# A change to a kernel

A Trainium2 kernel in Tile for eight cores. Each change is traced through the code before it is run; then its result is given, and at the end why.

## The inputs

From the reference program:

~~~python
kernel_name = 'mk_seq_postln_d2_jaxref_r4_6b682e'
~~~

The reference program's inputs, by name, type and shape, before any split over the cores:

~~~text
L0_attn_x: bfloat16 [8, 1024, 256]
L0_attn_qkv_weight: bfloat16 [768, 256]
L0_attn_proj_weight: bfloat16 [256, 256]
L0_attn_proj_bias: bfloat16 [256]
L0_ffn_router_w: bfloat16 [8, 256]
L0_ffn_router_b: bfloat16 [8]
L0_ffn_experts_inter: bfloat16 [7, 256, 1024]
L0_ffn_experts_out: bfloat16 [7, 1024, 256]
L1_attn_W_q: bfloat16 [256, 256]
L1_attn_W_k: bfloat16 [256, 256]
L1_attn_W_v: bfloat16 [256, 256]
L1_attn_b_q: bfloat16 [256]
L1_attn_b_k: bfloat16 [256]
L1_attn_b_v: bfloat16 [256]
L1_ffn_gate: bfloat16 [8, 256]
L1_ffn_corr_bias: bfloat16 [8]
L1_ffn_w1: bfloat16 [8, 128, 128]
L1_ffn_w2: bfloat16 [8, 128, 128]
L1_ffn_fc1_w: bfloat16 [128, 256]
L1_ffn_fc2_w: bfloat16 [256, 128]
L1_ffn_up_w: bfloat16 [1024, 256]
L1_ffn_down_w: bfloat16 [256, 1024]
~~~

## The kernel

This version passes the check below.

~~~python
from contextlib import ExitStack
import numpy as np
import ml_dtypes
import concourse.bass as bass
from concourse import mybir
from concourse.kernels.custom_comms.mesh import tile_mesh_allgather_device, tile_mesh_alltoall_device
from concourse.replica_groups import get_cc_xor_peer_info
GROUPS = [list(range(8))]
F = mybir.ActivationFunctionType
A = mybir.AluOpType
X = mybir.AxisListType.X
F32, BF, F16 = mybir.dt.float32, mybir.dt.bfloat16, mybir.dt.float16
U32 = mybir.dt.uint32
E = mybir.EngineType
CH = ((0, 1), (1, 1), (2, 2), (4, 2), (6, 1), (7, 1))
S = 160
NS = 7 * S
NK = (NS + 127) // 128
CAP = 1024.0
def input_shard_spec():
    return {}
def _consts():
    eye = np.eye(128)
    tri = np.triu(np.ones((128, 128)), 1)
    ones = np.ones((128, 128))
    blk = np.kron(np.eye(16), np.ones((8, 8)))
    blk16 = np.kron(np.eye(16), np.ones((8, 1)))
    iota = np.tile(np.arange(S)[None, :], (128, 1))
    slot = np.full((128, NK), -5.0)
    for k in range(NK):
        for p in range(128):
            s = k * 128 + p
            if s < NS:
                slot[p, k] = s % S
    i8 = np.tile(np.arange(8)[None, :], (128, 1))
    c16 = np.concatenate([eye, tri, ones, iota], 1).astype(np.float16)
    cb = np.concatenate([eye, ones], 1).astype(ml_dtypes.bfloat16)
    c32 = np.concatenate([blk, blk16, slot, i8, np.full((128, 1), 1e-5), np.full((128, 1), 1e-15 / 1024), np.ones((128, 1))], 1).astype(np.float32)
    lt = (np.arange(8)[None, :] < np.arange(8)[:, None]).astype(np.float32)
    return c16, cb, c32, lt
def kernel(tc, ins, outs):
    nc = tc.nc
    c16n, cbn, c32n, ltn = _consts()
    c16d, cbd, c32d, ltd = (nc.inline_tensor(a, name=n) for a, n in ((c16n, "k16"), (cbn, "kbf"), (c32n, "k32"), (ltn, "klt")))
    out = outs[0]
    with (
        tc.sbuf_pool(name="sb", bufs=1) as sb,
        tc.sbuf_pool(name="wk", bufs=2) as wk,
        ExitStack() as late,
        tc.tile_pool(name="dr", bufs=1, space=bass.MemoryType.DRAM) as dr,
        tc.manual_schedule(engines={E.SP}),
        ExitStack() as man,
    ):
        moe, att, psA = ExitStack(), ExitStack(), ExitStack()
        mp = moe.enter_context(tc.sbuf_pool(name="mp", bufs=1))
        x1p = moe.enter_context(tc.sbuf_pool(name="x1p", bufs=1))
        ap = att.enter_context(tc.sbuf_pool(name="ap", bufs=1))
        ps = [psA.enter_context(tc.psum_pool(name="psA", bufs=1))]
        nmm = [8]
        def mm512():
            return ps[0].tile([128, 512], F32, name="mm", bufs=nmm[0])
        def tr16(dt):
            return mm512()[:].bitcast(dt)
        cnt = [0]
        def ev(eng, o, i, func=F.Copy):
            if eng == "a":
                nc.scalar.activation(o, i, func)
            elif func == F.Relu:
                nc.vector.tensor_scalar(o, i, 0.0, None, op0=A.max)
            else:
                nc.vector.tensor_copy(o, i)
        def evac(o, i, func=F.Copy):
            cnt[0] += 1
            ev("a" if cnt[0] % 2 else "v", o, i, func)
        c16 = sb.tile([128, c16n.shape[1]], F16, name="c16")
        cb = sb.tile([128, cbn.shape[1]], BF, name="cb")
        c32 = sb.tile([128, c32n.shape[1]], F32, name="c32")
        lt = sb.tile([128, 8], F32, name="lt")
        eye16, tri16, ones16, iota16 = (c16[:, a:b] for a, b in ((0, 128), (128, 256), (256, 384), (384, 384 + S)))
        eyeb, onesb = cb[:, 0:128], cb[:, 128:256]
        blk, blk16, slotc, i8c = (c32[:, a:b] for a, b in ((0, 128), (128, 144), (144, 144 + NK), (144 + NK, 152 + NK)))
        epsc = c32[:, 152 + NK : 153 + NK]
        epsd = c32[:, 153 + NK : 154 + NK]
        onec = c32[:, 154 + NK : 155 + NK]
        x = ins["L0_attn_x"]
        qkvw = ap.tile([128, 6, 256], BF, name="qkvw")
        qsrc = ins["L0_attn_qkv_weight"].rearrange("(a p) c -> p a c", p=128)
        nc.scalar.dma_start(out=qkvw[:, 2:6], in_=qsrc[:, 2:6])
        nc.sync.dma_start(out=cb[:], in_=cbd[:, :])
        nc.scalar.preload_act_table_set("natural_log_exp_and_others")
        pid = nc.sync.partition_id()
        xb = ap.tile([128, 8, 256], BF, name="xb")
        xsrc = x[bass.ds(pid, 1)].rearrange("o (p t) c -> p (o t) c", t=8)
        for h in range(2):
            nc.sync.dma_start(out=xb[:, 4 * h : 4 * h + 4], in_=xsrc[:, 4 * h : 4 * h + 4])
        xi = sb.tile([128, 8, 256], BF, name="xi")
        xis = x.rearrange("b (j r) c -> j r b c", r=8)[:, bass.ds(pid, 1)].rearrange("j o b c -> j (o b) c")
        nc.scalar.dma_start(out=qkvw[:, 0:2], in_=qsrc[:, 0:2])
        for h in range(2):
            nc.sync.dma_start(out=xi[:, 4 * h : 4 * h + 4], in_=xis[:, 4 * h : 4 * h + 4])
        nc.sync.dma_start(out=c32[:], in_=c32d[:, :])
        nc.sync.dma_start(out=c16[:], in_=c16d[:, :])
        nc.sync.dma_start(out=lt[:], in_=ltd[bass.ds(pid, 1), :].to_broadcast([128, 8]))
        def load(name, shape, src, pool=None):
            t = (pool or sb).tile(shape, BF, name=name)
            nc.sync.dma_start(out=t[:], in_=src[:] if not isinstance(src, bass.AP) else src)
            return t
        projw = load("projw", [128, 2, 256], ins["L0_attn_proj_weight"].rearrange("(a p) c -> p a c", p=128))
        pb = load("pb", [1, 256], ins["L0_attn_proj_bias"].rearrange("(o c) -> o c", o=1))
        rw = load("rw", [8, 256], ins["L0_ffn_router_w"])
        rb = load("rb", [1, 8], ins["L0_ffn_router_b"].rearrange("(o c) -> o c", o=1))
        wi, wo = [], []
        def load_expert(e):
            wi.append(load(f"wi{e}", [128, 2, 1024], ins["L0_ffn_experts_inter"][e].rearrange("(a p) i -> p a i", p=128), mp))
            wo.append(load(f"wo{e}", [128, 8, 256], ins["L0_ffn_experts_out"][e].rearrange("(a p) c -> p a c", p=128), mp))
        load_expert(0)
        def transposes(dst3, blocks, ident, dt, eng=None):
            P = blocks[0].shape[0]
            t = tr16(dt)
            v = t[:, 0 : len(blocks) * P].rearrange("p (n q) -> p n q", q=P)
            for n, b in enumerate(blocks):
                nc.tensor.transpose(v[:, n, :], b, ident)
            (evac if eng is None else (lambda o, i: ev(eng, o, i)))(dst3, v)
        wqkvT = ap.tile([128, 2, 6, 128], BF, name="wqkvT")
        xbT = ap.tile([128, 2, 8, 128], BF, name="xbT")
        xiT = ap.tile([128, 2, 8, 128], BF, name="xiT")
        for c in range(2):
            transposes(wqkvT[:, c, 2:6], [qkvw[:, a, c * 128 : c * 128 + 128] for a in range(2, 6)], eyeb, BF)
        kk = ap.tile([128, 8, 256], BF, name="kk")
        vv = ap.tile([128, 8, 2, 130], BF, name="vv")
        nc.gpsimd.memset(vv[:, :, :, 128:130], 1.0)
        for h in range(2):
            for c in range(2):
                transposes(xbT[:, c, 4 * h : 4 * h + 4], [xb[:, t, c * 128 : c * 128 + 128] for t in range(4 * h, 4 * h + 4)], eyeb, BF)
        vkp = [mm512() for i in range(2)]
        def vk_acc(t):
            for i in range(2):
                nc.tensor.matmul(vkp[i][:, 0:129], lhsT=kk[:, t, i * 128 : i * 128 + 128], rhs=vv[:, t, i, 0:129], start=(t == 0), stop=(t == 7))
        for t in range(8):
            p = mm512()
            for c in range(2):
                nc.tensor.matmul(p[:], lhsT=xbT[:, c, t], rhs=wqkvT[:, c, 2:6].rearrange("p a q -> p (a q)"), start=(c == 0), stop=(c == 1))
            ev("av"[t % 2], kk[:, t], p[:, 0:256], F.Relu)
            ev("av"[t % 2], vv[:, t, :, 0:128], p[:, 256:512].rearrange("p (i q) -> p i q", i=2), F.Relu)
            if t > 1:
                vk_acc(t - 2)
        vk_acc(6)
        vk_acc(7)
        pay = ap.tile([128, 2, 9], F32, name="pay")
        for i in range(2):
            vm = wk.tile([128, 128], F32, name="vm")
            nc.vector.scalar_tensor_tensor(vm[:], vkp[i][:, 0:128], 1.0 / 1024, blk, op0=A.mult, op1=A.mult)
            nc.vector.reduce_sum(pay[:, i, 0:8], vm[:].rearrange("p (h e) -> p e h", e=8), axis=X)
            nc.vector.tensor_scalar(pay[:, i, 8:9], vkp[i][:, 128:129], 1.0 / 1024, None, op0=A.mult)
        vka = ap.tile([128, 16, 9], F32, name="vka")
        tile_mesh_allgather_device(tc, vka[:].rearrange("p (r i) f -> p r (i f)", r=8), pay[:].rearrange("p i f -> p (i f)"), "R p f -> S p R f", replica_groups=GROUPS)
        hold = sb.tile([1, 8], F32, name="hold")
        nc.sync.dma_start(out=hold[:], in_=vka[0:1, 0, 0:8])
        wq = load("wq", [128, 2, 256], ins["L1_attn_W_q"].rearrange("(a p) c -> p a c", p=128))
        wk_ = load("wk_", [128, 2, 256], ins["L1_attn_W_k"].rearrange("(a p) c -> p a c", p=128))
        wv = load("wv", [128, 2, 256], ins["L1_attn_W_v"].rearrange("(a p) c -> p a c", p=128))
        bq = load("bq", [128, 2], ins["L1_attn_b_q"].rearrange("(a p) -> p a", p=128))
        gate = load("gate", [8, 256], ins["L1_ffn_gate"])
        up = load("up", [128, 8, 256], ins["L1_ffn_up_w"].rearrange("(a p) c -> p a c", p=128))
        fc1 = load("fc1", [128, 256], ins["L1_ffn_fc1_w"])
        fc2 = load("fc2", [128, 2, 128], ins["L1_ffn_fc2_w"].rearrange("(a p) l -> p a l", p=128))
        w1 = load("w1", [128, 8, 128], ins["L1_ffn_w1"].rearrange("e i l -> i e l"))
        load_expert(1)
        w2 = load("w2", [128, 8, 128], ins["L1_ffn_w2"].rearrange("e l i -> l e i"))
        down = load("down", [128, 2, 1024], ins["L1_ffn_down_w"].rearrange("(a p) s -> p a s", p=128))
        for e in range(2, 4):
            load_expert(e)
        bv = load("bv", [128, 256], ins["L1_attn_b_v"].rearrange("(o c) -> o c", o=1).to_broadcast([128, 256]))
        cbias = load("cbias", [128, 8], ins["L1_ffn_corr_bias"].rearrange("(o c) -> o c", o=1).to_broadcast([128, 8]))
        for c in range(2):
            transposes(wqkvT[:, c, 0:2], [qkvw[:, a, c * 128 : c * 128 + 128] for a in range(2)], eyeb, BF)
        qT = ap.tile([128, 2, 8, 128], BF, name="qT")
        for h in range(2):
            for c in range(2):
                transposes(xiT[:, c, 4 * h : 4 * h + 4], [xi[:, t, c * 128 : c * 128 + 128] for t in range(4 * h, 4 * h + 4)], eyeb, BF, "a")
        for h in range(2):
            for i in range(2):
                p = mm512()
                for c in range(2):
                    nc.tensor.matmul(p[:], lhsT=wqkvT[:, c, i], rhs=xiT[:, c, 4 * h : 4 * h + 4].rearrange("p a q -> p (a q)"), start=(c == 0), stop=(c == 1))
                ev("a", qT[:, i, 4 * h : 4 * h + 4].rearrange("p a q -> p (a q)"), p[:], F.Relu)
        projT = sb.tile([128, 2, 2, 128], BF, name="projT")
        for c in range(2):
            transposes(projT[:, c], [projw[:, a, c * 128 : c * 128 + 128] for a in range(2)], eyeb, BF, "a")
        rwT = sb.tile([128, 2, 8], BF, name="rwT")
        transposes(rwT[:], [rw[:, c * 128 : c * 128 + 128] for c in range(2)], eyeb[0:8, 0:8], BF, "a")
        vkx = ap.tile([128, 16, 144], F16, name="vkx")
        blk_h = blk16.unsqueeze(1).to_broadcast([128, 16, 16])
        nc.gpsimd.tensor_tensor(vkx[:, :, 128:144], blk_h, vka[:, :, 8:9].to_broadcast([128, 16, 16]), op=A.mult)
        for h in range(4):
            r = slice(4 * h, 4 * h + 4)
            nc.vector.tensor_tensor(
                vkx[:, r, 0:128].rearrange("p r (h e) -> p r h e", e=8),
                vka[:, r, 0:8].unsqueeze(2).to_broadcast([128, 4, 16, 8]),
                blk16.unsqueeze(1).unsqueeze(3).to_broadcast([128, 4, 16, 8]),
                op=A.mult,
            )
        def ln_stats(src, mv):
            st = wk.tile([128, 6], F32, name="st", bufs=4)
            nc.vector.bn_stats(st[:], src)
            nc.vector.bn_aggr(mv, st[:])
        def ln_rstd(mv, n):
            l = wk.tile([128, 8], F32, name="lnl", bufs=4)
            nc.scalar.activation(l[:, 0:n], mv[:, :, 1], F.Ln, bias=epsc)
            nc.scalar.activation(mv[:, :, 1], l[:, 0:n], F.Exp, scale=-0.5)
        def ln_mul(mv):
            nc.vector.scalar_tensor_tensor(mv[:, :, 0], mv[:, :, 0], -1.0, mv[:, :, 1], op0=A.mult, op1=A.mult)
        def ln_fin(mv, n, mid=None):
            ln_rstd(mv, n)
            if mid is not None:
                mid()
            ln_mul(mv)
        def ln_apply(eng, dst, src, mv):
            if eng == "a":
                nc.scalar.activation(dst, src, F.Identity, bias=mv[:, 0:1], scale=mv[:, 1:2])
            else:
                nc.vector.tensor_scalar(dst, src, mv[:, 1:2], mv[:, 0:1], op0=A.mult, op1=A.add)
        pi = ap.tile([128, 8, 256], F16, name="pi")
        rec = ap.tile([128, 8, 32], F32, name="rec")
        lnd = ap.tile([128, 8, 32], F32, name="lnd")
        x1 = sb.tile([128, 8, 256], F16, name="x1")
        piT = ap.tile([128, 2, 8, 128], F16, name="piT")
        mv1 = sb.tile([128, 8, 2], F32, name="mv1")
        x1T = x1p.tile([128, 2, 8, 128], F16, name="x1T")
        lg = sb.tile([128, 8, 8], F32, name="lg")
        v8 = sb.tile([128, 8, 8], F32, name="v8")
        ix8 = sb.tile([128, 8, 8], U32, name="ix8")
        pps = {}
        def l0_a(g):
            ps_ = []
            for b in (2 * g, 2 * g + 1):
                p = mm512()
                for i in range(2):
                    nc.tensor.matmul(p[:, i * 144 : i * 144 + 144], lhsT=qT[:, i, b], rhs=vkx[:, 2 * b + i], start=True, stop=True)
                ps_.append((b, p[:, 0:288].rearrange("p (i n) -> p i n", i=2)))
            for b, pv in ps_:
                nc.scalar.activation(lnd[:, b].rearrange("p (i n) -> p i n", i=2), pv[:, :, 128:144], F.Ln, bias=epsd)
            nc.scalar.activation(rec[:, 2 * g : 2 * g + 2], lnd[:, 2 * g : 2 * g + 2], F.Exp, scale=-1.0)
            for b, pv in ps_:
                nc.vector.tensor_tensor(
                    pi[:, b].rearrange("p (i h e) -> p i h e", i=2, e=8),
                    pv[:, :, 0:128].rearrange("p i (h e) -> p i h e", e=8),
                    rec[:, b].rearrange("p (i h) -> p i h", i=2).unsqueeze(3).to_broadcast([128, 2, 16, 8]),
                    op=A.mult,
                )
        def pair_T(dst, src, g, eng):
            t = tr16(F16)
            v = t[:, 0:512].rearrange("p (c b q) -> p c b q", c=2, b=2)
            for b in range(2):
                for c in range(2):
                    nc.tensor.transpose(v[:, c, b], src[:, 2 * g + b, c * 128 : c * 128 + 128], eye16)
            ev(eng, dst[:, :, 2 * g : 2 * g + 2], v)
        def l0_c(g):
            pps[g] = []
            for b in (2 * g, 2 * g + 1):
                p = mm512()
                for c in range(2):
                    nc.tensor.matmul(p[:, 0:256], lhsT=piT[:, c, b], rhs=projT[:, c].rearrange("p a q -> p (a q)"), start=(c == 0), stop=False)
                nc.tensor.matmul(p[:, 0:256], lhsT=onesb[0:1, :], rhs=pb[:], start=False, stop=False)
                nc.tensor.matmul(p[:, 0:256], lhsT=eyeb, rhs=xi[:, b], start=False, stop=True)
                pps[g].append((b, p))
            sts = [wk.tile([128, 6], F32, name="st", bufs=4) for k in range(2)]
            for st, (b, p) in zip(sts, pps[g]):
                nc.vector.bn_stats(st[:], p[:, 0:256])
            for st, (b, p) in zip(sts, pps[g]):
                nc.vector.bn_aggr(mv1[:, b], st[:])
            ln_rstd(mv1[:, 2 * g : 2 * g + 2], 2)
        def l0_d(g):
            ln_mul(mv1[:, 2 * g : 2 * g + 2])
            for b, p in pps[g]:
                ln_apply("a", x1[:, b], p[:, 0:256], mv1[:, b])
        def l0_f(g):
            p = mm512()
            for k in range(2):
                b = 2 * g + k
                for c in range(2):
                    nc.tensor.matmul(p[:, k * 8 : k * 8 + 8], lhsT=x1T[:, c, b], rhs=rwT[:, c], start=(c == 0), stop=False)
                nc.tensor.matmul(p[:, k * 8 : k * 8 + 8], lhsT=onesb[0:1, :], rhs=rb[:], start=False, stop=True)
            nc.vector.tensor_copy(lg[:, 2 * g : 2 * g + 2].rearrange("p a b -> p (a b)"), p[:, 0:16])
            for b in (2 * g, 2 * g + 1):
                nc.vector.max(v8[:, b], lg[:, b])
            for b in (2 * g, 2 * g + 1):
                nc.vector.max_index(ix8[:, b], v8[:, b], lg[:, b])
        man.enter_context(tc.manual_schedule(engines={E.PE, E.Activation, E.DVE}))
        wqT = sb.tile([128, 2, 2, 128], BF, name="wqT")
        wkT = sb.tile([128, 2, 2, 128], BF, name="wkT")
        def prep_qk():
            for c in range(2):
                transposes(wqT[:, c], [wq[:, a, c * 128 : c * 128 + 128] for a in range(2)], eyeb, BF, "a")
                transposes(wkT[:, c], [wk_[:, a, c * 128 : c * 128 + 128] for a in range(2)], eyeb, BF, "a")
        M = sb.tile([128, 2, 256], F16, name="M")
        u = sb.tile([128, 2], F32, name="u")
        def prep_M():
            for a in range(2):
                p = mm512()
                for c in range(2):
                    nc.tensor.matmul(p[:, 0:256], lhsT=wqT[:, c, a], rhs=wkT[:, c].rearrange("p a q -> p (a q)"), start=(c == 0), stop=(c == 1))
                nc.scalar.activation(M[:, a], p[:, 0:256], F.Copy, scale=1.0 / 16)
                p = mm512()
                for c in range(2):
                    nc.tensor.matmul(p[:, 0:1], lhsT=wkT[:, c, a], rhs=bq[:, c : c + 1], start=(c == 0), stop=(c == 1))
                nc.scalar.activation(u[:, a : a + 1], p[:, 0:1], F.Copy, scale=1.0 / 16)
        gateT = sb.tile([128, 2, 8], BF, name="gateT")
        w1T = sb.tile([128, 8, 128], BF, name="w1T")
        w2T = sb.tile([128, 8, 128], BF, name="w2T")
        fc1T = sb.tile([128, 2, 128], BF, name="fc1T")
        fc2T = sb.tile([128, 2, 128], BF, name="fc2T")
        upT = sb.tile([128, 2, 8, 128], BF, name="upT")
        downT = sb.tile([128, 8, 2, 128], BF, name="downT")
        fills = [
            prep_qk,
            lambda: transposes(gateT[:], [gate[:, c * 128 : c * 128 + 128] for c in range(2)], eyeb[0:8, 0:8], BF, "a"),
            lambda: transposes(fc1T[:], [fc1[:, c * 128 : c * 128 + 128] for c in range(2)], eyeb, BF, "a"),
            lambda: transposes(fc2T[:], [fc2[:, a] for a in range(2)], eyeb, BF, "a"),
            lambda: transposes(upT[:, 0], [up[:, a, 0:128] for a in range(8)], eyeb, BF, "a"),
            lambda: transposes(upT[:, 1], [up[:, a, 128:256] for a in range(8)], eyeb, BF, "a"),
            lambda: transposes(w1T[:], [w1[:, e] for e in range(8)], eyeb, BF, "a"),
            lambda: transposes(w2T[:], [w2[:, e] for e in range(8)], eyeb, BF, "a"),
            lambda: transposes(downT[:, 0:4].rearrange("p k a q -> p (k a) q"), [down[:, a, k * 128 : k * 128 + 128] for k in range(4) for a in range(2)], eyeb, BF, "a"),
            lambda: transposes(downT[:, 4:8].rearrange("p k a q -> p (k a) q"), [down[:, a, k * 128 : k * 128 + 128] for k in range(4, 8) for a in range(2)], eyeb, BF, "a"),
        ]
        def fill(n=1):
            for f in fills[:n]:
                f()
            del fills[:n]
        stages = dict(
            A=l0_a,
            B=lambda g: pair_T(piT, pi, g, "a"),
            C=l0_c,
            D=l0_d,
            E=lambda g: pair_T(x1T, x1, g, "v"),
            F=l0_f,
            W=lambda g: fill(),
        )
        for step in "A0 A1 A2 B0 A3 B1 C0 B2 C1 D0 B3 C2 E0 D1 C3 F0 E1 D2 F1 E2 D3 F2 E3 F3".split():
            stages[step[0]](int(step[1]))
        att.close()
        gp = moe.enter_context(tc.sbuf_pool(name="gp", bufs=1, reuse_waits="tile"))
        B88 = [128, 8, 8]
        sh = sb.tile(B88, F32, name="sh")
        nc.vector.tensor_tensor(sh[:], lg[:], v8[:, :, 0:1].to_broadcast(B88), op=A.subtract)
        ex = sb.tile(B88, F32, name="ex")
        nc.scalar.activation(ex[:], sh[:], F.Exp)
        fill(6)
        i8b = i8c.unsqueeze(1).to_broadcast(B88)
        m0 = sb.tile(B88, F32, name="m0")
        nc.vector.tensor_tensor(m0[:], i8b, ix8[:, :, 0:1].to_broadcast(B88), op=A.is_equal)
        m1 = sb.tile(B88, F32, name="m1")
        nc.vector.tensor_tensor(m1[:], i8b, ix8[:, :, 1:2].to_broadcast(B88), op=A.is_equal)
        nc.vector.tensor_tensor(m0[:], m0[:], m1[:], op=A.add)
        nc.vector.tensor_tensor(m0[:], m0[:], ex[:], op=A.mult)
        mk = sb.tile(B88, F16, name="mk")
        nc.vector.tensor_scalar(mk[:], m0[:], 0.0, None, op0=A.is_gt)
        sm = sb.tile([128, 8], F32, name="sm")
        nc.vector.reduce_sum(sm[:], ex[:], axis=X)
        rs = sb.tile([128, 8], F32, name="rs")
        nc.vector.reciprocal(rs[:], sm[:])
        ws = sb.tile(B88, F32, name="ws")
        nc.vector.tensor_tensor(ws[:], m0[:], rs[:].unsqueeze(2).to_broadcast(B88), op=A.mult)
        mka = sb.tile([128, 8, 64], F16, name="mka")
        tile_mesh_allgather_device(tc, mka[:], mk[:].rearrange("p a b -> p (a b)"), "R p f -> S p R f", replica_groups=GROUPS)
        nc.sync.dma_start(out=hold[:], in_=mka[0:1, 0, 0:16].bitcast(F32))
        for e in range(4, 7):
            load_expert(e)
        def prefix(p, m3, extra):
            nc.tensor.matmul(p[:, 0:64], lhsT=tri16, rhs=m3.rearrange("p a b -> p (a b)"), start=True, stop=False)
            for b in range(7):
                nc.tensor.matmul(
                    p[:, 8 * (b + 1) : 64], lhsT=ones16, rhs=m3[:, b : b + 1].to_broadcast([128, 7 - b, 8]), start=False, stop=(b == 6 and extra is None)
                )
            if extra is not None:
                nc.tensor.matmul(p[:, 0:64], lhsT=eye16, rhs=extra.rearrange("p a b -> p (a b)"), start=False, stop=True)
        lrp = mm512()
        prefix(lrp, mk[:], None)
        lr = sb.tile(B88, F32, name="lr")
        lrp3 = lrp[:, 0:64].rearrange("p (a b) -> p a b", b=8)
        nc.vector.scalar_tensor_tensor(lr[:], lrp3, 1.0, mk[:], op0=A.add, op1=A.mult)
        nc.vector.tensor_scalar(lr[:], lr[:], -1.0, None, op0=A.add)
        nw = sb.tile([128, 8], F32, name="nw")
        G = gp.tile([128, 8, NS], F16, name="G")
        xgT = gp.tile([128, 2, NS], F16, name="xgT")
        def build_G(e):
            for b in range(8):
                nc.vector.tensor_scalar(
                    G[:, b, e * S : e * S + S], iota16, lr[:, b, e : e + 1], ws[:, b, e : e + 1], op0=A.is_equal, op1=A.mult
                )
        def gather(e):
            p = mm512()
            for c in range(2):
                for b in range(8):
                    nc.tensor.matmul(p[:, c * S : c * S + S], lhsT=x1[:, b, c * 128 : c * 128 + 128], rhs=G[:, b, e * S : e * S + S], start=(b == 0), stop=(b == 7))
            ev("a", xgT[:, :, e * S : e * S + S], p[:, 0 : 2 * S].rearrange("p (c s) -> p c s", c=2))
        x1n = gp.tile([128, 8, 256], F16, name="x1n")
        wov = sb.tile([128, 8, 7], F32, name="wov")
        lrk = sb.tile(B88, F16, name="lrk")
        ovm = sb.tile([128, 8, 7], F16, name="ovm")
        ovi = sb.tile([1, 8], mybir.dt.int32, name="ovi")
        def r2(b):
            return G[:, b, 512:1024].bitcast(F32)
        def extra(e):
            for h in range(2):
                for i in range(8):
                    p = mm512()
                    for c in range(2):
                        nc.tensor.matmul(p[:], lhsT=wi[e][:, c, i * 128 : i * 128 + 128], rhs=x1T[:, c, 4 * h : 4 * h + 4].rearrange("p a q -> p (a q)"), start=(c == 0), stop=(c == 1))
                    ev("v", G[:, i, 0:512], p[:], F.Relu)
                for b in range(4 * h, 4 * h + 4):
                    p = mm512()
                    for i in range(8):
                        q = b % 4 * 128
                        nc.tensor.matmul(p[:, 0:256], lhsT=G[:, i, q : q + 128], rhs=wo[e][:, i], start=(i == 0), stop=(i == 7))
                    nc.vector.scalar_tensor_tensor(r2(b), p[:, 0:256], wov[:, b, e : e + 1], r2(b), op0=A.mult, op1=A.add)
        msum = sb.tile(B88, F16, name="msum")
        msl = sb.tile(B88, F16, name="msl")
        mkl = sb.tile([128, 8, 64], F16, name="mkl")
        def positions():
            nc.vector.tensor_tensor(mkl[:], mka[:], lt[:].unsqueeze(2).to_broadcast([128, 8, 64]), op=A.mult)
            with nc.allow_low_precision("counts up to 8 are exact"):
                nc.vector.reduce_sum(msum[:].rearrange("p a b -> p (a b)"), mka[:].rearrange("p r f -> p f r"), axis=X)
                nc.vector.reduce_sum(msl[:].rearrange("p a b -> p (a b)"), mkl[:].rearrange("p r f -> p f r"), axis=X)
        def positions_b():
            posp = mm512()
            prefix(posp, msum[:], msl[:])
            kp = sb.tile(B88, F32, name="kp")
            nc.vector.scalar_tensor_tensor(kp[:], posp[:, 0:64].rearrange("p (a b) -> p a b", b=8), CAP, mk[:], op0=A.is_lt, op1=A.mult)
            nc.vector.scalar_tensor_tensor(kp[:], lr[:], 1.0, kp[:], op0=A.add, op1=A.mult)
            nc.vector.tensor_scalar(lrk[:], kp[:], -1.0, None, op0=A.add)
            nc.vector.tensor_scalar(nw[:], ws[:, :, 7], 1.0, None, op0=A.add)
            for b in range(8):
                nc.gpsimd.tensor_scalar(x1n[:, b], x1[:, b], nw[:, b : b + 1], None, op0=A.mult)
            nc.vector.scalar_tensor_tensor(wov[:], lrk[:, :, 0:7], float(S), ws[:, :, 0:7], op0=A.is_ge, op1=A.mult)
            nc.vector.tensor_scalar(ovm[:], wov[:], 0.0, None, op0=A.is_gt)
        def positions_c():
            tp = tr16(F16)
            nc.tensor.transpose(tp[0:64, 0:128], lrk[:].rearrange("p a b -> p (a b)"), eye16)
            lrT = sb.tile([64, 128], F16, name="lrT")
            nc.vector.tensor_copy(lrT[:], tp[0:64, 0:128])
            lrd = dr.tile([8, 8, 128], F16, name="lrd")
            nc.sync.dma_start(out=lrd[:].rearrange("e b j -> b e j"), in_=lrT[:])
            nc.gpsimd.memset(GT[:, NK - 1], -1.0)
            for e in range(7):
                s = e * S
                while s < e * S + S:
                    k, p0 = divmod(s, 128)
                    n = min(128 - p0, e * S + S - s)
                    nc.sync.dma_start(out=GT[p0 : p0 + n, k], in_=lrd[e].rearrange("b j -> (b j)").unsqueeze(0).to_broadcast([n, 1024]))
                    s += n
        def overflow():
            op_ = mm512()
            nc.tensor.matmul(op_[0:1, 0:56], lhsT=ones16[:, 0:1], rhs=ovm[:].rearrange("p a b -> p (a b)"), start=True, stop=True)
            ove = sb.tile([1, 8], F32, name="ove")
            nc.vector.reduce_sum(ove[:, 0:7], op_[0:1, 0:56].rearrange("p (a b) -> p b a", b=7), axis=X)
            nc.vector.reduce_sum(ove[:, 7:8], ove[:, 0:7], axis=X)
            nc.vector.tensor_scalar(ove[:], ove[:], 1.0, None, op0=A.min)
            nc.vector.tensor_copy(ovi[:], ove[:])
        GT = gp.tile([128, NK, 1024], F16, name="GT")
        oT = gp.tile([128, 2, NK * 128], F16, name="oT")
        nc.gpsimd.memset(oT[:, :, NS:], 0.0)
        og = gp.tile([128, NK, 2, 128], F16, name="og")
        hTs = {}
        def exp_up(e):
            hT = wk.tile([128, 8, S], F16, name="hT", bufs=3)
            for n_, g in enumerate(((0, 1, 2), (3, 4, 5), (6, 7))):
                p = mm512()
                for n, i in enumerate(g):
                    for c in range(2):
                        nc.tensor.matmul(p[:, n * S : n * S + S], lhsT=wi[e][:, c, i * 128 : i * 128 + 128], rhs=xgT[:, c, e * S : e * S + S], start=(c == 0), stop=(c == 1))
                ev("a", hT[:, g[0] : g[-1] + 1].rearrange("p a s -> p (a s)"), p[:, 0 : len(g) * S], F.Relu)
            hTs[e] = hT
        def exp_down(e):
            p = mm512()
            for c in range(2):
                for i in range(8):
                    nc.tensor.matmul(p[:, c * S : c * S + S], lhsT=wo[e][:, i, c * 128 : c * 128 + 128], rhs=hTs[e][:, i], start=(i == 0), stop=(i == 7))
            ev("a", oT[:, :, e * S : e * S + S], p[:, 0 : 2 * S].rearrange("p (c s) -> p c s", c=2))
        def ogt(k0, k1):
            transposes(og[:, k0:k1].rearrange("p k c q -> p (k c) q"), [oT[:, c, k * 128 : k * 128 + 128] for k in range(k0, k1) for c in range(2)], eye16, F16)
        build_G(0)
        gather(0)
        build_G(1)
        fill(1)
        prep_M()
        gather(1)
        busy = (E.PE, E.DVE)
        exp_up(0)
        for e in range(1, 7):
            if e + 1 < 7:
                build_G(e + 1)
                gather(e + 1)
            if e == 1:
                positions()
            if e == 2:
                positions_b()
            if e == 3:
                positions_c()
            if e == 4:
                overflow()
            exp_up(e)
            exp_down(e - 1)
            if e >= 5:
                for k in (3 * e - 15, 3 * e - 14, 3 * e - 13):
                    nc.vector.tensor_scalar(GT[:, k], GT[:, k], slotc[:, k : k + 1], None, op0=A.is_equal)
            if e == 5:
                ogt(0, 4)
        exp_down(6)
        for k in range(6, NK):
            nc.vector.tensor_scalar(GT[:, k], GT[:, k], slotc[:, k : k + 1], None, op0=A.is_equal)
        ogt(4, 7)
        ogt(7, 9)
        x2 = sb.tile([128, 8, 256], F16, name="x2")
        mv2 = sb.tile([128, 8, 2], F32, name="mv2")
        pend = None
        for b in range(8):
            p = mm512()
            for k in range(NK):
                nc.tensor.matmul(p[:, 0:256], lhsT=GT[:, k, b * 128 : b * 128 + 128], rhs=og[:, k].rearrange("p c q -> p (c q)"), start=(k == 0), stop=(k == NK - 1))
            nc.vector.tensor_tensor(r2(b), x1n[:, b], p[:, 0:256], op=A.add)
            ln_stats(r2(b), mv2[:, b])
            if pend is not None:
                ln_mul(mv2[:, pend : pend + 2])
                for k in (pend, pend + 1):
                    ln_apply("a", x2[:, k], r2(k), mv2[:, k])
                pend = None
            if b % 2:
                ln_rstd(mv2[:, b - 1 : b + 1], 2)
                pend = b - 1
        ln_mul(mv2[:, 6:8])
        for k in (6, 7):
            ln_apply("a", x2[:, k], r2(k), mv2[:, k])
        fill(3)
        over = nc.values_load(ovi[0:1, 7:8], engines=busy, min_val=0, max_val=1)
        for arm in tc.Switch({g: over for g in busy}, n=2):
            if arm:
                for e in range(7):
                    one = nc.values_load(ovi[0:1, e : e + 1], engines=busy, min_val=0, max_val=1)
                    for inner in tc.Switch({g: one for g in busy}, n=2):
                        if inner:
                            extra(e)
                for b in range(8):
                    ln_stats(r2(b), mv2[:, b])
                nc.vector.tensor_scalar(mv2[:, :, 1], mv2[:, :, 1], 1e-5, -0.5, op0=A.add, op1=A.pow)
                for b in range(8):
                    nc.vector.tensor_scalar(x2[:, b], r2(b), mv2[:, b, 0:1], mv2[:, b, 1:2], op0=A.subtract, op1=A.mult)
        xa = sb.tile([128, 8, 256], F16, name="xa")
        tile_mesh_alltoall_device(tc, xa[:], x2[:], replica_groups=GROUPS)
        moe.close()
        psA.close()
        fp = late.enter_context(tc.sbuf_pool(name="fp", bufs=1, reuse_waits="tile"))
        psB = late
        ps[0] = psB.enter_context(tc.psum_pool(name="psB", bufs=1, reuse_waits="tile"))
        every = [fp.tile([128, 7, n, 256], BF, name=f"every{g}") for g, (t0, n) in enumerate(CH)]
        nmm[0] = 4
        xaT = fp.tile([128, 2, 8, 128], F16, name="xaT")
        for h in range(2):
            for c in range(2):
                transposes(xaT[:, c, 4 * h : 4 * h + 4], [xa[:, t, c * 128 : c * 128 + 128] for t in range(4 * h, 4 * h + 4)], eye16, F16, "av"[c])
        def half(t3, c, h):
            return t3[:, c, 4 * h : 4 * h + 4].rearrange("p a q -> p (a q)")
        def big():
            return ps[0].tile([128, 1024], F32, name="S", bufs=2)
        gT = fp.tile([128, 2, 8, 128], F16, name="gT")
        def make_g(h):
            for a in range(2):
                p = mm512()
                for c in range(2):
                    nc.tensor.matmul(p[:], lhsT=M[:, c, a * 128 : a * 128 + 128], rhs=half(xaT, c, h), start=(c == 0), stop=(c == 1))
                if a:
                    nc.vector.tensor_scalar(half(gT, a, h), p[:], u[:, a : a + 1], None, op0=A.add)
                else:
                    nc.scalar.activation(half(gT, a, h), p[:], F.Identity, bias=u[:, a : a + 1])
        xav = fp.tile([128, 8, 256], F32, name="xav")
        for t in range(8):
            nc.gpsimd.tensor_tensor(xav[:, t], xa[:, t], bv[:], op=A.add)
        V = fp.tile([128, 8, 256], F16, name="V")
        x3 = fp.tile([128, 8, 256], F16, name="x3")
        x3T = fp.tile([128, 2, 8, 128], F16, name="x3T")
        mv3 = sb.tile([128, 8, 2], F32, name="mv3")
        st3 = {}
        def att_S(t):
            p = big()
            for h in range(2):
                for c in range(2):
                    nc.tensor.matmul(p[:, h * 512 : h * 512 + 512], lhsT=gT[:, c, t], rhs=half(xaT, c, h), start=(c == 0), stop=(c == 1))
            mx = wk.tile([128, 1], F32, name="mx", bufs=4)
            st3[t] = (p, mx)
        def att_M(t):
            p, mx = st3[t]
            nc.vector.reduce_max(mx[:], p[:], axis=X, negate=True)
        def att_E(t):
            p, mx = st3[t]
            P = fp.tile([128, 8, 128], F16, name="P", bufs=3)
            rsum = wk.tile([128, 1], F32, name="rsum", bufs=4)
            nc.scalar.activation(P[:].rearrange("p a q -> p (a q)"), p[:], F.Exp, bias=mx[:], accum_out=rsum[:])
            st3[t] = [P, rsum]
        def att_T(t):
            tt = tr16(F16)
            v = tt.rearrange("p (n q) -> p n q", q=128)
            for k in range(8):
                nc.tensor.transpose(v[:, k], st3[t][0][:, k], eye16)
            st3[t].append(v)
        def att_P(t):
            PT = fp.tile([128, 8, 128], F16, name="PT", bufs=2)
            ev("a", PT[:], st3[t][2])
            st3[t] = [PT, st3[t][1]]
        def att_V(t):
            PT, rsum = st3[t]
            rinv = wk.tile([128, 1], F32, name="rinv", bufs=4)
            nc.vector.reciprocal(rinv[:], rsum[:])
            p = mm512()
            for k in range(8):
                nc.tensor.matmul(p[:, 0:256], lhsT=PT[:, k], rhs=V[:, k], start=(k == 0), stop=(k == 7))
            r = wk.tile([128, 256], F32, name="r", bufs=4)
            nc.vector.scalar_tensor_tensor(r[:], p[:, 0:256], rinv[:], xav[:, t], op0=A.mult, op1=A.add)
            st3[t] = r
        def att_B(t):
            st = wk.tile([128, 6], F32, name="st", bufs=4)
            nc.vector.bn_stats(st[:], st3[t][:])
            return st
        def att_A(t):
            nc.vector.bn_aggr(mv3[:, t], att_B(t)[:])
        def att_L(t):
            l = wk.tile([128, 1], F32, name="l3", bufs=4)
            nc.scalar.activation(l[:], mv3[:, t, 1:2], F.Ln, bias=epsc)
            nc.scalar.activation(l[:], l[:], F.Exp, scale=-0.5)
            nc.gpsimd.tensor_scalar(x3[:, t], st3[t][:], mv3[:, t, 0:1], l[:], op0=A.subtract, op1=A.mult)
        def att_X(t):
            transposes(x3T[:, :, t], [x3[:, t, c * 128 : c * 128 + 128] for c in range(2)], eye16, F16, "v")
        def make_V(t):
            p = mm512()
            for k in range(2):
                for c in range(2):
                    nc.tensor.matmul(p[:, k * 256 : k * 256 + 256], lhsT=xaT[:, c, t + k], rhs=wv[:, c], start=(c == 0), stop=(c == 1))
            ev("a", V[:, t : t + 2].rearrange("p a q -> p (a q)"), p[:])
        wdB = [fp.tile([128, 8, 512], F16, name=f"wdB{h}") for h in range(2)]
        def gate_steps(h):
            B4 = [128, 4, 8]
            V_ = nc.vector
            def tile_(n, shape, dt=F32):
                return wk.tile(shape, dt, name=n, bufs=2)
            p = mm512()
            for t in range(4):
                for c in range(2):
                    nc.tensor.matmul(p[:, t * 8 : t * 8 + 8], lhsT=x3T[:, c, 4 * h + t], rhs=gateT[:, c], start=(c == 0), stop=(c == 1))
            e1 = tile_("e1", [128, 32])
            e2 = tile_("e2", [128, 32])
            nc.scalar.activation(e2[:], p[:, 0:32], F.Abs)
            nc.scalar.activation(e1[:], p[:, 0:32], F.Relu, scale=-1.0)
            nc.scalar.activation(e2[:], e2[:], F.Exp, scale=-1.0)
            nc.scalar.activation(e2[:], e2[:], F.Ln, bias=onec)
            yield
            V_.tensor_tensor(e1[:], e1[:], e2[:], op=A.add)
            sc = tile_("sc", B4)
            nc.scalar.activation(sc[:].rearrange("p a b -> p (a b)"), e1[:], F.Exp, scale=-1.0)
            yield
            sf = tile_("sf", B4)
            V_.tensor_tensor(sf[:], sc[:], cbias[:].unsqueeze(1).to_broadcast(B4), op=A.add)
            sg = sf[:].rearrange("p a (g k) -> p (a g) k", k=4)
            hi = tile_("hi", [128, 8, 2])
            lo = tile_("lo", [128, 8, 2])
            V_.tensor_tensor(hi[:], sg[:, :, 0:2], sg[:, :, 2:4], op=A.max)
            V_.tensor_tensor(lo[:], sg[:, :, 0:2], sg[:, :, 2:4], op=A.add)
            t1 = tile_("t1", [128, 8])
            t2 = tile_("t2", [128, 8])
            V_.tensor_tensor(t1[:], hi[:, :, 0], hi[:, :, 1], op=A.add)
            V_.tensor_tensor(t2[:], lo[:, :, 0], lo[:, :, 1], op=A.max)
            V_.tensor_tensor(t1[:], t1[:], t2[:], op=A.max)
            yield
            gs = t1[:].rearrange("p (a g) -> p a g", g=2)
            gm = tile_("gm", [128, 4, 2])
            V_.tensor_tensor(gm[:, :, 0], gs[:, :, 0], gs[:, :, 1], op=A.is_ge)
            V_.tensor_tensor(gm[:, :, 1], gs[:, :, 0], gs[:, :, 1], op=A.is_lt)
            V_.tensor_tensor(sg, sg, gm[:].rearrange("p a g -> p (a g)").unsqueeze(2).to_broadcast([128, 8, 4]), op=A.mult)
            v8b = tile_("v8b", B4)
            ix8b = tile_("ix8b", B4, U32)
            for t in range(4):
                V_.max(v8b[:, t], sf[:, t])
            yield
            for t in range(4):
                V_.max_index(ix8b[:, t], v8b[:, t], sf[:, t])
            yield
            i8b4 = i8c.unsqueeze(1).to_broadcast(B4)
            g0 = tile_("g0", B4)
            g1 = tile_("g1", B4)
            V_.tensor_tensor(g0[:], i8b4, ix8b[:, :, 0:1].to_broadcast(B4), op=A.is_equal)
            V_.tensor_tensor(g1[:], i8b4, ix8b[:, :, 1:2].to_broadcast(B4), op=A.is_equal)
            V_.tensor_tensor(g0[:], g0[:], g1[:], op=A.add)
            V_.tensor_tensor(g0[:], g0[:], sc[:], op=A.mult)
            yield
            gsum = tile_("gsum", [128, 4])
            V_.reduce_sum(gsum[:], g0[:], axis=X)
            V_.tensor_scalar(gsum[:], gsum[:], 1e-20, None, op0=A.add)
            V_.reciprocal(gsum[:], gsum[:])
            wd = tile_("wd", B4, F16)
            V_.tensor_tensor(wd[:], g0[:], gsum[:].unsqueeze(2).to_broadcast(B4), op=A.mult)
            yield
            tp = tr16(F16)
            nc.tensor.transpose(tp[0:32, 0:128], wd[:].rearrange("p a b -> p (a b)"), eye16)
            wdT = wk.tile([32, 128], F16, name="wdT")
            V_.tensor_copy(wdT[:], tp[0:32, 0:128])
            wdd = dr.tile([8, 4, 128], F16, name=f"wdd{h}")
            nc.sync.dma_start(out=wdd[:].rearrange("e b j -> b e j"), in_=wdT[:])
            nc.sync.dma_start(out=wdB[h][:], in_=wdd[:].rearrange("e b j -> e (b j)").unsqueeze(0).to_broadcast([128, 8, 512]))
            yield
        hs = fp.tile([128, 8, 1024], BF, name="hs")
        latT = sb.tile([128, 1024], F16, name="latT")
        cT = sb.tile([128, 1024], BF, name="cT")
        y = fp.tile([128, 8, 256], BF, name="y")
        mv4 = sb.tile([128, 8, 2], F32, name="mv4")
        acc, ras = [None, None], [None, None]
        def lat(h):
            p = mm512()
            for c in range(2):
                nc.tensor.matmul(p[:], lhsT=fc1T[:, c], rhs=half(x3T, c, h), start=(c == 0), stop=(c == 1))
            ev("a", latT[:, h * 512 : h * 512 + 512], p[:])
        def square(o, i, n):
            if n == 2:
                nc.gpsimd.tensor_tensor(o[:, 0], i[:, 0], i[:, 0], op=A.mult)
                nc.vector.tensor_tensor(o[:, 1], i[:, 1], i[:, 1], op=A.mult)
            else:
                nc.vector.tensor_tensor(o, i, i, op=A.mult)
        def U(h, s0, n=2):
            p = big() if n == 2 else mm512()
            for k in range(n):
                for c in range(2):
                    nc.tensor.matmul(p[:, k * 512 : k * 512 + 512], lhsT=upT[:, c, s0 + k], rhs=half(x3T, c, h), start=(c == 0), stop=(c == 1))
            hv = hs[:, s0 : s0 + n, h * 512 : h * 512 + 512]
            nc.scalar.activation(hv, p[:].rearrange("p (n q) -> p n q", q=512), F.Relu)
        def SU(h, s0, n=2):
            hv = hs[:, s0 : s0 + n, h * 512 : h * 512 + 512]
            square(hv, hv, n)
        def D(h, t):
            if t == 0:
                acc[h] = [None, None]
            if t % 2 == 0:
                acc[h][t // 2] = mm512()[:].rearrange("p (a q) -> p a q", q=256)
            for s in range(8):
                q = (4 * h + t) * 128
                nc.tensor.matmul(acc[h][t // 2][:, t % 2], lhsT=hs[:, s, q : q + 128], rhs=downT[:, s].rearrange("p a q -> p (a q)"), start=(s == 0 and t % 2 == 0), stop=False, skip_group_check=True)
        def R(h, e0, n=2):
            if e0 == 0:
                ras[h] = (fp.tile([128, 8, 512], BF, name="ra", bufs=1), fp.tile([128, 8, 512], BF, name=f"rq{h}"))
            ra, rq = ras[h]
            p = big() if n == 2 else mm512()
            for k in range(n):
                nc.tensor.matmul(p[:, k * 512 : k * 512 + 512], lhsT=w1T[:, e0 + k], rhs=latT[:, h * 512 : h * 512 + 512], start=True, stop=True)
            nc.scalar.activation(ra[:, e0 : e0 + n], p[:].rearrange("p (n q) -> p n q", q=512), F.Relu)
        def SR(h, e0, n=2):
            ra, rq = ras[h]
            nc.vector.tensor_tensor(rq[:, e0 : e0 + n], ra[:, e0 : e0 + n], ra[:, e0 : e0 + n], op=A.mult)
        def routed_w(h, es=(0, 2, 4, 6)):
            rq = ras[h][1]
            for e in es:
                nc.vector.tensor_tensor(rq[:, e : e + 2], rq[:, e : e + 2], wdB[h][:, e : e + 2], op=A.mult)
        def routed_down(h):
            p = big()[:, 0:512]
            for n, e in enumerate(range(8)):
                nc.tensor.matmul(p, lhsT=w2T[:, e], rhs=ras[h][1][:, e], start=(n == 0), stop=(n == 7))
            ev("a", cT[:, h * 512 : h * 512 + 512], p)
        r4 = {}
        def finish(t0, mid=(None, None)):
            h = t0 // 4
            for t in range(t0, t0 + 4):
                nc.tensor.matmul(acc[h][t % 4 // 2][:, t % 2], lhsT=cT[:, t * 128 : t * 128 + 128], rhs=fc2T[:].rearrange("p a q -> p (a q)"), start=False, stop=False, skip_group_check=True)
                nc.tensor.matmul(acc[h][t % 4 // 2][:, t % 2], lhsT=eye16, rhs=x3[:, t], start=False, stop=True, skip_group_check=True)
            for t in range(t0, t0 + 4, 2):
                st = [wk.tile([128, 6], F32, name="st", bufs=4) for k in range(2)]
                for k in range(2):
                    nc.vector.bn_stats(st[k][:], acc[h][t % 4 // 2][:, k])
                for k in range(2):
                    nc.vector.bn_aggr(mv4[:, t + k], st[k][:])
                ln_fin(mv4[:, t : t + 2], 2, mid[t % 4 // 2])
                for k in range(2):
                    ln_apply("a", y[:, t + k], acc[h][t % 4 // 2][:, k], mv4[:, t + k])
        def send(g):
            t0, n = CH[g]
            for arm in tc.SwitchCoreId([E.Pool], n=128):
                r = arm.logical % 8
                if r:
                    to = get_cc_xor_peer_info(arm.logical, r, node_id_4=arm.node_id_4)
                    cc.remote_dma(every[g][:, r - 1], y[:, t0 : t0 + n], remote_sem=cc.sems[g], pid=to.peer_pid, routing_id=to.peer_routing_id, dma_engine_mask=to.peer_dma_mask)
                elif g == 0:
                    cc.wait_entry_barrier(synchronizes=[e[:] for e in every])
        def receive(g):
            for arm in tc.SwitchCoreId([E.Pool], n=128):
                if arm.logical % 8 == 0:
                    inc = sum(bin(get_cc_xor_peer_info(arm.logical + q, q, node_id_4=arm.node_id_4).peer_dma_mask).count("1") for q in range(1, 8))
                    cc.wait_inc(cc.sems[g], inc, acquire=[every[g][:]])
        with (
            tc.manual_schedule(engines={E.Pool}),
            tc.collective(replica_groups=GROUPS, shared_outs=[e[:] for e in every], sems=len(CH)) as cc,
        ):
            make_g(0)
            att_S(0)
            att_M(0)
            for t in range(0, 8):
                st = None
                if 0 <= t - 1 < 8:
                    att_T(t - 1)
                if t < 7:
                    att_S(t + 1)
                if t < 8:
                    att_E(t)
                if t == 1:
                    make_g(1)
                if t < 2:
                    make_V(4 * t)
                    make_V(4 * t + 2)
                if 0 <= t - 2 < 8:
                    att_V(t - 2)
                if 0 <= t - 3 < 8:
                    att_L(t - 3)
                if 0 <= t - 4 < 8:
                    att_X(t - 4)
                if 0 <= t - 2 < 8:
                    st = att_B(t - 2)
                if t < 7:
                    att_M(t + 1)
                if st is not None:
                    nc.vector.bn_aggr(mv3[:, t - 2], st[:])
                if 0 <= t - 1 < 8:
                    att_P(t - 1)
            att_T(7)
            att_V(6)
            att_L(5)
            att_X(4)
            att_A(6)
            att_P(7)
            g0 = gate_steps(0)
            next(g0)
            att_L(6)
            U(0, 0)
            next(g0)
            att_V(7)
            att_A(7)
            att_X(5)
            U(0, 2)
            att_L(7)
            SU(0, 0)
            next(g0)
            U(0, 4)
            att_X(6)
            SU(0, 2)
            next(g0)
            next(g0)
            U(0, 6)
            next(g0)
            lat(0)
            R(0, 0)
            att_X(7)
            g1 = gate_steps(1)
            next(g1)
            next(g0)
            R(0, 2)
            next(g1)
            next(g0)
            lat(1)
            SU(0, 4)
            next(g1)
            R(0, 4)
            next(g1)
            SU(0, 6)
            R(0, 6)
            next(g1)
            SR(0, 0)
            next(g1)
            U(1, 0)
            next(g1)
            SR(0, 2)
            U(1, 2)
            D(0, 0)
            next(g1)
            SR(0, 4)
            SU(1, 0)
            U(1, 4)
            D(0, 1)
            SR(0, 6)
            routed_w(0, (0, 2))
            SU(1, 2)
            U(1, 6)
            D(0, 2)
            routed_w(0, (4, 6))
            SU(1, 4)
            R(1, 0)
            D(0, 3)
            SU(1, 6)
            R(1, 2)
            SR(1, 0)
            R(1, 4)
            routed_down(0)
            SR(1, 2)
            R(1, 6)
            SR(1, 4)
            D(1, 0)
            routed_w(1, (0,))
            SR(1, 6)
            finish(0, (lambda: routed_w(1, (2,)), lambda: routed_w(1, (4,))))
            routed_w(1, (6,))
            for g in range(3):
                send(g)
                receive(g)
            D(1, 1)
            D(1, 2)
            D(1, 3)
            routed_down(1)
            finish(4)
            for g in range(3, len(CH)):
                send(g)
                receive(g)
            for r in tc.Switch({E.SP: pid}, n=8):
                if r == 0:
                    for g, (t0, n) in enumerate(CH):
                        o = out.rearrange("b (j r) c -> j b r c", r=8)[:, :, t0 : t0 + n]
                        nc.sync.dma_start(out=o[:, 0], in_=y[:, t0 : t0 + n])
                        nc.sync.dma_start(out=o[:, 1:8], in_=every[g][:])
~~~

## The check

Each version is built for the chip and then run in the instruction-level simulator with its race detector on. The run must end, and the outputs must be finite and agree with the reference within bounds. A version can fail by a data race, a semaphore race, a deadlock, NaN or inf, wrong values, a read of memory that it has not written, or a refusal by the build. The simulator fills memory that was never written with NaN and refuses most reads of bytes that still belong to an earlier tile. Tile gives a tile its slot at its first write; tiles of one tag take their slots in the order in which the code first writes them, while other ready work may be reordered; a deadlock over slots is found when the kernel is built.

## Change 1, to the kernel above

~~~diff
--- before.py
+++ after.py
@@ -13,7 +13,7 @@
 U32 = mybir.dt.uint32
 E = mybir.EngineType
 CH = ((0, 1), (1, 1), (2, 2), (4, 2), (6, 1), (7, 1))
-S = 160
+S = 148
 NS = 7 * S
 NK = (NS + 127) // 128
 CAP = 1024.0
@@ -543,7 +543,19 @@
                             extra(e)
                 for b in range(8):
                     ln_stats(r2(b), mv2[:, b])
-                nc.vector.tensor_scalar(mv2[:, :, 1], mv2[:, :, 1], 1e-5, -0.5, op0=A.add, op1=A.pow)
+                u = wk.tile([128, 8], F32, name="nwu", bufs=1)
+                y = wk.tile([128, 8], F32, name="nwy", bufs=1)
+                z = wk.tile([128, 8], F32, name="nwz", bufs=1)
+                I32 = mybir.dt.int32
+                nc.vector.tensor_scalar(u[:], mv2[:, :, 1], 1e-5, None, op0=A.add)
+                nc.vector.tensor_scalar(z[:].bitcast(I32), u[:].bitcast(I32), 1, None, op0=A.logical_shift_right)
+                nc.vector.tensor_scalar(y[:].bitcast(I32), z[:].bitcast(I32), -1.0, float(0x5F3759DF), op0=A.mult, op1=A.add)
+                for _ in range(4):
+                    nc.vector.tensor_tensor(z[:], y[:], y[:], op=A.mult)
+                    nc.vector.tensor_tensor(z[:], z[:], u[:], op=A.mult)
+                    nc.vector.tensor_scalar(z[:], z[:], -0.5, 1.5, op0=A.mult, op1=A.add)
+                    nc.vector.tensor_tensor(y[:], y[:], z[:], op=A.mult)
+                nc.vector.tensor_copy(mv2[:, :, 1], y[:])
                 for b in range(8):
                     nc.vector.tensor_scalar(x2[:, b], r2(b), mv2[:, b, 0:1], mv2[:, b, 1:2], op0=A.subtract, op1=A.mult)
         xa = sb.tile([128, 8, 256], F16, name="xa")
~~~

### Trace

1. The diff, hunk by hunk.
 - Hunk 1: `S = 160` becomes `S = 148`. `NS`, `NK`, `iota`, `slot`, the column offsets of `c16` and `c32`, and the tiles `G`, `xgT`, `oT`, `hT` follow from it. So do the overflow test `float(S)` and the slot-to-partition loop in `positions_c`.
 - Hunk 2: inside the arm `if arm:` of `tc.Switch({g: over for g in busy}, n=2)`, the `A.pow` instruction goes. Three `wk` tiles with tags `nwu`, `nwy`, `nwz` arrive (`[128, 8]` F32, one buffer each), bound to the Python names `u`, `y`, `z`, with `I32`. A shift, an integer affine, four Newton rounds and a copy back to `mv2[:, :, 1]` follow, all on DVE.

2. Shapes with S = 148. `NS` = 7·148 = 1036, and `NK` = (1036 + 127)//128 = 9, as with 160 (1120 → 9). `c16` is 384 + 148 = 532 columns, and `c32` keeps its offsets. In `gather`, 2·148 = 296 columns fit a 512-column bank. In `exp_up`, the groups of three take 444. Does `r2` still fit? It takes `G[:, b, 512:1024]`, and a row of `G` has 1036 columns. Its byte start is 2072·b + 1024, a multiple of 4, so the fp32 view is aligned. `extra` uses columns 0 to 511. These close.

3. Scatter coverage in `positions_c`. For e = 0, s runs 0 to 147: 128 rows in k = 0, then 20 rows in k = 1. For e = 3, s runs 444 to 591: k = 3 from p0 = 60 for 68 rows, then k = 4 for 80 rows. For e = 6, s runs 888 to 1035: k = 6 from p0 = 120 for 8 rows, k = 7 for 128, k = 8 for 12. The rest of k = 8 has the memset of -1.0, and `slotc` there is -5, so the one-hot is zero. `oT[:, :, NS:]` zeroes columns 1036 to 1151. Every byte of `GT` and `oT` that is read has a writer.

4. Does `ogt(0, 4)` at e = 5 still find its columns? It reads `oT` columns 0 to 511. `exp_down(4)` has been issued just before, so columns 0 to 739 are written. At the end, `ogt(7, 9)` reads 896 to 1151, with `exp_down(6)` covering 888 to 1035 and the memset the rest. This closes.

5. Does a smaller S lose tokens? `wov` takes `lrk >= S`, and `overflow` raises `ovi`, after which `extra(e)` recomputes those tokens. A rank of 148 or more matches no column of `iota16`, so `G` omits it and `extra` adds it once. Only the likelihood of taking the arm grows, separately on each core.

6. The new arithmetic. `u` = variance + 1e-5. The shift runs on int32 views, which the Trainium skill describes as raw-bit and exact. The affine `-z + 0x5F3759DF` runs in fp32; the skill says integers are exact only below 2^24, and the value is near 1.6e9, so it rounds to a multiple of at most 128. That perturbs the seed in its low bits only, and four Newton rounds `z = 1.5 - 0.5·u·y²`, `y = y·z` converge from it. All operands are SBUF tiles of 128 partitions starting at partition 0. The arithmetic is sound; the copy writes `mv2[:, :, 1]` before the `x2` loop reads it.

7. Who else uses the names? All this is straight-line code of `kernel`, so `u`, `y`, `z` are locals of `kernel`. `z` and `I32` have no other reader. `y` is later rebound by `y = fp.tile([128, 8, 256], BF, name="y")` before `finish` and `send` run, so that name closes.

8. `u` was bound earlier by `u = sb.tile([128, 2], F32, name="u")`. `prep_M` writes it through `nc.scalar.activation(u[:, a : a + 1], p[:, 0:1], F.Copy, scale=1.0 / 16)`. `prep_M()` is called after `fill(1)`, before the Switch, so it fills the old tile. Who reads `u` afterwards? `make_g`, with `F.Identity, bias=u[:, a : a + 1]` for a = 0 and `tensor_scalar(..., u[:, a : a + 1], None, op0=A.add)` for a = 1. It is called as `make_g(0)` and, at t = 1, `make_g(1)`, both after the arm has been traced.

9. Is the old tile restored? Python closures look a variable up at call time, and no line binds `u` again between the Switch and `make_g(0)`. The arm's Python body runs while the kernel is built, whatever the runtime value of `over`. So `make_g` takes columns 0 and 1 of `nwu`. Shape `[128, 1]` and dtype F32 match, so no shape check stands out there.

10. What is in `nwu` then? Its only writer is the first new `tensor_scalar`, inside the arm. On a core where `ovi[0, 7]` is 0 that instruction does not run. The tag `nwu` has its own one-buffer slot in `wk`, a pool open from the beginning, and no other line writes that tag. The bytes are the NaN fill. `gT` = M·xa + NaN is NaN in both halves; `att_S` contracts over it, the scores are NaN, and so are `P`, `x3` and `y`.

11. On a core that takes the arm, `nwu` holds variance + 1e-5 for rows b = 0 and 1 of each token partition, where the query bias folded through `W_k` belongs: finite but wrong scores. Could all eight cores take it? `CAP` = 1024 over eight interleaved cores is about 128 kept tokens an expert, below 148, so some cores staying below on all seven experts is likely; the actual counts are not printed.

12. Weighing. The shape change and the Newton code close. The rebinding of `u` is certain on every schedule: NaN on cores without overflow, wrong values on those with it. The unwritten bytes show themselves as NaN in `gT` and the scores, so the forecast is NaN; an explicit unwritten-read report is the nearest alternative label.

Verdict before the run: it produces NaN or inf (chance of passing: 3 in 100).

### Result

The version read memory that it had not written, or went out of bounds.

~~~text
concourse.bass_interp.WorkerFailure: Worker process crashed during simulation: 4 (exit code 1), 7 (exit code 1)
Worker 4 raised RuntimeError: Attempt to read data for sbuf tensor nwu_2623 (id: 147) accessed memory that's uninitialized
(The other workers' errors are in this exception's `raised`, and on stderr.)
~~~

## Trying a fix

Steps 8 to 10 found this fault. `nwu_2623` is the arm's `nwu` tile; `make_g` reads it because the Python name `u` was rebound. Workers 4 and 7 stopped at an uninitialized read of it, consistent with cores where the arm's writer did not run.

~~~diff
--- before.py
+++ after.py
@@ -544,14 +544,14 @@
                 for b in range(8):
                     ln_stats(r2(b), mv2[:, b])
-                u = wk.tile([128, 8], F32, name="nwu", bufs=1)
+                nwu = wk.tile([128, 8], F32, name="nwu", bufs=1)
                 y = wk.tile([128, 8], F32, name="nwy", bufs=1)
                 z = wk.tile([128, 8], F32, name="nwz", bufs=1)
                 I32 = mybir.dt.int32
-                nc.vector.tensor_scalar(u[:], mv2[:, :, 1], 1e-5, None, op0=A.add)
-                nc.vector.tensor_scalar(z[:].bitcast(I32), u[:].bitcast(I32), 1, None, op0=A.logical_shift_right)
+                nc.vector.tensor_scalar(nwu[:], mv2[:, :, 1], 1e-5, None, op0=A.add)
+                nc.vector.tensor_scalar(z[:].bitcast(I32), nwu[:].bitcast(I32), 1, None, op0=A.logical_shift_right)
                 nc.vector.tensor_scalar(y[:].bitcast(I32), z[:].bitcast(I32), -1.0, float(0x5F3759DF), op0=A.mult, op1=A.add)
                 for _ in range(4):
                     nc.vector.tensor_tensor(z[:], y[:], y[:], op=A.mult)
-                    nc.vector.tensor_tensor(z[:], z[:], u[:], op=A.mult)
+                    nc.vector.tensor_tensor(z[:], z[:], nwu[:], op=A.mult)
                     nc.vector.tensor_scalar(z[:], z[:], -0.5, 1.5, op0=A.mult, op1=A.add)
                     nc.vector.tensor_tensor(y[:], y[:], z[:], op=A.mult)
~~~

It should pass. With `nwu` as its own name, `make_g` again reads the two-column `u` that `prep_M` fills. `y` is rebound before `finish` and `send`, and `z` has no later reader. No tile or instruction is added. The remaining risk is a fault hidden so far: the int32 seed arithmetic in the arm, or overflow at S = 148 shifting a value out of bounds. Both look sound. Chance of passing: 90 in 100.

The patched version passed the check.

The run confirms that separating the names closes the fault; the patched version was not run on a chip. The patch cures it and gives up nothing: S = 148 and the Newton rounds stay. Giving the `sb` tile another name in `prep_M` and `make_g` would serve too. "Workers 4 and 7 stopped at an uninitialized read of it" guesses for 7: only worker 4's error is printed. The run does not show whether a core took the arm.

## Why change 1 failed

The rule is Python scoping: a closure looks its variable up when it is called, so the last binding traced before the call decides which tile `make_g` reads. The original kernel had the same `make_g` lines, protected because `u` had one binding.

On a chip. By the code, cores that skip the arm add stale SBUF bytes as the bias, and cores that take it add variance plus 1e-5 (not run).

The trace in hindsight. Steps 8 to 10 decided it in naming the rebinding and the missing writer; the predicted symptom did not come.

Step 10, "`gT` = M·xa + NaN is NaN in both halves", and step 12, "The unwritten bytes show themselves as NaN in `gT` and the scores", are false of this check: the simulator refused the read as uninitialized before a NaN could spread from it. Step 12 did name that report as the nearest alternative.

The counts of steps 2 to 4 recompute correctly. Step 6's "the value is near 1.6e9" is true only of the constant `0x5F3759DF`: for a variance near 1 the affine's result is near 1.06e9. The bound of 128 on the rounding still holds. Step 11 rested on an estimate of token counts. The result settles that at least worker 4 skipped the arm, since inside it the write precedes every read. The pass of the patched version agrees with step 12's finding that the shape change closes; it tests the Newton code only if some core took the arm, which the result does not say.

To carry over. When a change binds a local name anywhere in a long kernel function, check whether the name already has a binding that later code, or a nested function called later, still needs. A conditional arm is no shelter: its Python body rebinds the name at build time, even on cores that skip the arm's instructions.
